# A change to a kernel

A Trainium2 kernel in raw Bass. Each change is traced through the code before it is run; then its result is given, and at the end why.

## The kernel

This version passes the check below. Parts that the changes do not touch are left out, as marked.

~~~python
from contextlib import ExitStack
import concourse.bass as bass
from concourse import mybir
P = 128
N = 3125
NT = -(-N // P)
NP = NT * P
D = 1024
KT = D // P
H = 4
C = D // H
E = 50000
EB = P
NB = -(-E // EB)
RING = 8
ITERS = -(-(NB + NT - 1) // RING)
VISITS = ITERS * RING
G = -(-VISITS // P)
VPAD = G * P
STEP = -(-VISITS // NT)
SPREAD = NT * STEP
AHEAD = 2
ROW1 = D + 4
NV = 10
BIG = float(2.0 ** 100)
SLOPE = 0.2
EPS = 1e-5
XP_BANKS = ((0, 1), (2, 3), (5, 6))
assert SPREAD <= VPAD and VISITS + AHEAD <= SPREAD and NT % 5 == 0
ALU = mybir.AluOpType
ACT = mybir.ActivationFunctionType
AX = mybir.AxisListType
# ... lines 33 to 35 left out
class Tally:
    def __init__(self, sem):
        self.sem, self.n, self.off, self.start = sem, 0, 0, 0
    def inc(self, ins):
        ins.then_inc(self.sem, 1)
        self.n += 1
    def value(self):
        return self.off + self.n
    def enter(self, i, per):
        self.off, self.start, self.per = i * per, self.n, per
    def leave(self, count):
        assert self.n - self.start == self.per, (self.n - self.start, self.per)
        self.off, self.n = 0, self.start + count * self.per
class Tile:
    def __init__(self, turn, slot):
        self.turn, self.at = turn, turn * 2 + slot
    def __add__(self, n):
        return self.at + n
    def __sub__(self, n):
        return self.at - n
    def __mul__(self, n):
        return self.at * n
def gnn_kernel(nc, xT, x, src_blocks, dst_blocks, w_blocks, W0, att_src, att_dst, bias0, W1, bias1, out):
    ctx = ExitStack()
    with ctx:
        def sb(name, shape, dt=F32):
            return ctx.enter_context(nc.sbuf_tensor(name, shape, dt))
        def sem(name):
            return ctx.enter_context(nc.semaphore(name))
        xp_dram = nc.dram_tensor("xp_rows", [NP, D], F32, kind="Internal").ap()
        as_dram = nc.dram_tensor("source_scores", [NP, H], F32, kind="Internal").ap()
        rel_dram = nc.dram_tensor("relative_dst", [VPAD, EB], BF16, kind="Internal").ap()
        x1_dram = nc.dram_tensor("x1_rows", [NP, ROW1], F32, kind="Internal").ap()
        psum = ctx.enter_context(nc.psum_tensor("psum", [P, 8, 512], F32))
        bank = [psum[:, i, :] for i in range(8)]
        def pair(b):
            return psum[:, 2 * b:2 * b + 2, :]
        sums = sb("sums", [P, NT * D])
        Wt = sb("Wt", [P, KT, D])
# ... lines 75 to 80 left out
        ident = sb("ident", [P, P])
        visit_no = sb("visit_no", [P, G])
# ... lines 83 to 92 left out
        def cut(tensor, at, n):
            return tensor[:, at:at + n]
        xT_flat = [cut(rows, b * D, D) for b in range(5)]
        xT_ring = [f.rearrange("p (k n) -> p k n", k=KT) for f in xT_flat]
        xp_stage = [cut(rows, (5 + b) * D, D) for b in range(2)]
        row_ring = [cut(rows, q * ROW1, ROW1) for q in range(RING)]
        x_in = [cut(rows, b * D, D) for b in range(2)]
        xp_in = [cut(rows, (2 + b) * D, D) for b in range(2)]
        mix = [cut(rows, (4 + b) * D, D) for b in range(2)]
        x1_out = [cut(rows, 6 * D + b * ROW1, ROW1) for b in range(2)]
# ... lines 103 to 108 left out
        spare = hots_flat[:, 2 * D:]
# ... lines 110 to 112 left out
        stats = [spare[:, 312 + b * 20:312 + b * 20 + 12] for b in range(2)]
        moments = [spare[:, 312 + b * 20 + 12:312 + b * 20 + 14] for b in range(2)]
        spread = [spare[:, 312 + b * 20 + 14:312 + b * 20 + 16] for b in range(2)]
        ones1 = spare[0:1, 352:352 + P]
        place = [0]
        def take(n):
            at = place[0]
            place[0] += n
            assert place[0] <= NT * D
            return cut(sums, at, n)
        def take3(a, b):
            return take(a * b).rearrange("p (a b) -> p a b", a=a)
# ... lines 125 to 131 left out
        seg = take(2 * H * G * EB).rearrange("p (a h g e) -> p a h g e", a=2, h=H, g=G)
# ... lines 133 to 140 left out
        late = place[0]
        wa = take3(KT, 2 * H)
# ... lines 143 to 168 left out
        zeros = take(P)
        near_tab = take(SPREAD * 3 * 2 * H // 2).bitcast(BF16)
        near_tab4 = near_tab.rearrange("p (u t k) -> p u t k", t=3, k=2 * H)
        tabT = carry_flat[0:NT, 0:2 * H * P]
        chosen = rst_flat[0:NT, 0:VPAD]
        tile_row = rst_flat[0:1, VPAD:2 * VPAD]
        print('PLACE',place[0],late,W2 if 0 else 0,NT*D)
        asT3 = asT.rearrange("p (u h) -> p u h", h=H)[:, RING:, :]
        seg_flat = seg.rearrange("p a h g e -> p (a h g e)")
        ends_i, ends_t, ends_f, endk = (seg_flat[:, n * 2 * NB:(n + 1) * 2 * NB] for n in range(4))
        ends_i, ends_t = ends_i.bitcast(I32), ends_t.bitcast(I32)
        span, ones_row = (seg_flat[:, n * NB:(n + 1) * NB] for n in (8, 9))
        ones_tiles = tip.rearrange("p a g h -> p (a g h)")[0:1, 0:NT]
        W2 = STEP * P // 2
# ... lines 183 to 191 left out
        def S(name):
            if name not in s:
                s[name] = sem(name)
            return s[name]
        for name in """vector_order vector_passed pool_order pool_passed consts ends_in W0_in att_in xT_in0 xT_in1 xT_in2 xT_in3 xT_in4
            xT_scored block_ends_ready block_ends_spread blocks_known blocks_in tiles_ready tiles_turned
            rel_clamped rel_stored rel_bc0 rel_bc1 rel_bc2 rel_bc3 rel_bc4 tile_row_ready tile_row_spread scores_turned chosen_ready visit_tab_done visit_tab_taken scratch_used sums_zero0 last_taken hotT_ready hotT_used
            spread_done spread_taken block_tips block_tips_turned tips_shifted tips_back wa_ready scores_out scores_stored
            edge_turned edge_taken src_index_ready xp_done xp_taken xp_copied xp_stored0 xp_stored1 W1_in
            index_copied scores_got0 scores_got1 source_scores_ready histo_ready histo_used histo_done histo_flags
# ... lines 202 to 211 left out
        def by_tiles(eng, body):
            with eng.Fori(0, NT // 2) as i:
                body(Tile(i, 0), 0)
                body(Tile(i, 1), 1)
            body(NT - 1, 0)
        def turn_of(j, b):
            return (j - b) // 2 if isinstance(j, int) else j.turn
        def ahead(eng, body):
            with eng.Fori(0, (NT - 3) // 2) as i:
                body(Tile(i, 0), 0)
                body(Tile(i, 1), 1)
            body(NT - 3, 0)
        def by_visits(eng, body):
            with eng.Fori(0, ITERS) as i:
                for k in range(RING):
                    body(i, k)
        def by_steps(eng, body):
            with eng.Fori(0, NT // 5) as i:
                for b in range(5):
                    body(i, b)
        def load_xT(eng, slots):
            with eng.Fori(0, NT // 5) as i:
                for b in slots:
                    eng.wait_ge(s["xT_scored"], i * 5 + b + 1)
                    eng.dma_start(xT_flat[b], xT[bass.ds(i * (5 * P) + b * P, P), :]).then_inc(s[f"xT_in{b}"], 16)
        block = ctx.enter_context(nc.Block())
        @block.sync
        def _(eng):
            with nc.allow_non_contiguous_dma(reason="two words of each block"):
                eng.dma_start(ends_i[0:1, 0:NB], dst_blocks[0:NB, 0:1].rearrange("b e -> e b")).then_inc(s["ends_in"], 16)
                eng.dma_start(ends_i[0:1, NB:2 * NB],
                              dst_blocks[0:NB, EB - 1:EB].rearrange("b e -> e b")).then_inc(s["ends_in"], 16)
            eng.dma_start(Wt[:, :, :], W0.rearrange("(k p) n -> p k n", p=P)).then_inc(s["W0_in"], 16)
            eng.dma_start(att[:, 0:H, :], att_src.unsqueeze(0).broadcast_to([P, H, C])).then_inc(s["att_in"], 16)
            eng.dma_start(att[:, H:2 * H, :], att_dst.unsqueeze(0).broadcast_to([P, H, C])).then_inc(s["att_in"], 16)
            load_xT(eng, (0, 2, 4))
            eng.wait_ge(s["rel_clamped"], 1)
            eng.dma_start(rel_dram.rearrange("(g s) e -> s g e", g=G), rel_c).then_inc(s["rel_stored"], 16)
            eng.wait_ge(s["rel_stored"], 16)
            flat = rel_dram.rearrange("s e -> (s e)").unsqueeze(0)
            for b in range(5):
                eng.wait_ge(s["xT_scored"], NT + b + 1)
                eng.dma_start(xT_flat[b], xT[b * P:(b + 1) * P, :]).then_inc(s[f"xT_in{b}"], 16)
            def load_rel(i, b):
                eng.wait_ge(s["hotT_ready"], i * 5 + b + (2 if b == 0 else 1))
                eng.dma_start(rel_bc[b % 2], flat[:, bass.ds(i * (5 * STEP * P) + b * STEP * P, STEP * P)]
                              .broadcast_to([P, STEP * P])).then_inc(s[f"rel_bc{b}"], 16)
            with eng.Fori(0, NT // 5 - 1) as i:
                for b in range(5):
                    load_rel(i, b)
                    eng.wait_ge(s["xp_done"], i * 10 + 2 * b + 2)
                    eng.dma_start(xT_flat[b], xT[bass.ds(i * (5 * P) + (5 + b) * P, P), :]).then_inc(s[f"xT_in{b}"], 16)
            for b in range(5):
                load_rel(NT // 5 - 1, b)
            eng.wait_ge(s["xp_done"], 2 * NT)
            eng.dma_start(Wt[:, :, :], W1.rearrange("(k p) n -> p k n", p=P)).then_inc(s["W1_in"], 16)
            eng.wait_ge(s["rows_used0"], RING + VISITS)
            eng.wait_ge(s["hot_ready0"], VISITS + AHEAD)
            eng.dma_start(bias_at[0:1, :], bias0.unsqueeze(0)).then_inc(s["bias0_in"], 16)
            def load_x(j, b):
                eng.wait_ge(s["x_free"], j + 1)
                eng.dma_start(x_in[b], x[bass.ds(j * P, P), :]).then_inc(s[f"x_in{b}"], 16)
                eng.dma_start(xp_in[b], xp_dram[bass.ds(j * P, P), :]).then_inc(s[f"x_in{b}"], 16)
            by_tiles(eng, load_x)
            eng.wait_ge(s["rows_used1"], RING + VISITS)
            eng.wait_ge(s["hot_ready1"], VISITS + AHEAD)
            eng.dma_start(bias_at, bias1.unsqueeze(0).broadcast_to([P, D])).then_inc(s["bias1_in"], 16)
            def load_x1(j, b):
                eng.wait_ge(s["x1_free"], j + 1)
                eng.dma_start(x1_in[b], x1_dram[bass.ds(j * P, P), 0:D]).then_inc(s[f"x1_in{b}"], 16)
            by_tiles(eng, load_x1)
        @block.gpsimd
        def _(eng):
            order = Tally(s["pool_order"])
            def passed(sem, value):
                eng.wait_ge(sem, value)
                eng.sem_inc(s["pool_passed"], 1)
# ... lines 289 to 291 left out
            for g in range(G):
                off = bass.IndirectOffsetOnAxis(ap=block_i[:, g:g + 1], axis=0)
                for to, dram in ((dst_i, dst_blocks), (src_i, src_blocks), (w_f, w_blocks)):
                    gp.indirect_dma_start(to[:, g, :], None, dram, off).then_inc(s["blocks_in"], 16)
            eng.wait_ge(s["src_index_ready"], 1)
            eng.wait_ge(s["scores_stored"], 16)
            def gather_scores(half, i, first):
                if not first:
                    passed(s[f"scores_got{half}"], i * 64)
                    order.inc(gp.tensor_copy(asT[:, bass.ds(i * (RING * H) + half * 4 * H, 4 * H)], stage[half]))
                order.inc(gp.tensor_copy(idx[:, half * 4:half * 4 + 4], srcT[:, bass.ds(i * RING + half * 4, 4)]))
                passed(order.sem, order.value())
                for q in range(4):
                    gp.indirect_dma_start(stage[half][:, q * H:(q + 1) * H], None, as_dram,
                                          bass.IndirectOffsetOnAxis(ap=idx[:, half * 4 + q:half * 4 + q + 1], axis=0)) \
                        .then_inc(s[f"scores_got{half}"], 16)
# ... lines 308 to 314 left out
            for half in range(2):
                eng.wait_ge(s[f"scores_got{half}"], 64 * ITERS)
                gp.tensor_copy(asT[:, ITERS * RING * H + half * 4 * H:ITERS * RING * H + half * 4 * H + 4 * H],
                               stage[half]).then_inc(s["source_scores_ready"], 1)
            def gather_rows(layer, table, width):
                def visits(i, k):
                    passed(s[f"rows_used{layer}"], i * RING + k + 2)
                    order.inc(gp.tensor_copy(idx[:, k:k + 2], srcT[:, bass.ds(i * RING + k, 2)]))
                    passed(order.sem, order.value())
                    for q in (k, k + 1):
                        gp.indirect_dma_start(row_ring[q][:, 0:width], None, table,
                                              bass.IndirectOffsetOnAxis(ap=idx[:, q:q + 1], axis=0)) \
                            .then_inc(s[f"rows_in{q}"], 16)
# ... lines 328 to 335 left out
            def store_x1(j, b):
                eng.wait_ge(s["sums_read"], j + 3)
                gp.tensor_copy(sums[:, bass.ds(j * D, D)], zero1[:, :].broadcast_to([P, D])).then_inc(s["sums_zero1"], 1)
                eng.wait_ge(s["x1_ready"], j + 1)
                gp.dma_start(x1_dram[bass.ds(j * P, P), :], x1_out[b]).then_inc(s[f"x1_stored{b}"], 16)
            by_tiles(eng, store_x1)
            eng.wait_ge(s["x1_stored0"], 16 * (NT - NT // 2))
            eng.wait_ge(s["x1_stored1"], 16 * (NT // 2))
            gather_rows(1, x1_dram, ROW1)
            def store_out(j, b):
                eng.wait_ge(s["out_ready"], j + 1)
                gp.dma_start(out[bass.ds(j * P, P), :], mix[b]).then_inc(s[f"out_stored{b}"], 16)
            with eng.Fori(0, NT // 2) as i:
                store_out(i * 2, 0)
                store_out(i * 2 + 1, 1)
            eng.wait_ge(s["out_ready"], NT)
            gp.dma_start(out[(NT - 1) * P:N, :], mix[0][0:N - (NT - 1) * P, :]).then_inc(s["out_stored0"], 16)
            eng.wait_ge(s["out_stored0"], 16 * (NT - NT // 2))
            eng.wait_ge(s["out_stored1"], 16 * (NT // 2))
        @block.tensor
        def _(eng):
# ... lines 357 to 376 left out
            for n, item in enumerate((src_f, rel_f, w_f, brk[:, 1])):
                for g in range(G):
                    ins = pe.transpose(bank[(0, 1, 3, 6)[n]][:, g * P:(g + 1) * P], item[:, g, :], ident[:, :])
                ins.then_inc(s["edge_taken"], 1)
            eng.wait_ge(s["wa_ready"], KT * 2 * H)
            with eng.Fori(0, NT // 5) as i:
                for b in range(5):
                    eng.wait_ge(s[f"xT_in{b}"], i * 16 + 16)
                    for k in range(KT):
                        ins = pe.matmul(bank[5][:, bass.ds(i * (5 * 2 * H) + b * 2 * H, 2 * H)], xT_ring[b][:, k, :],
                                        wa[:, k, :], start=(k == 0), stop=(k == KT - 1))
                    ins.then_inc(s["xT_scored"], 1)
            eng.wait_ge(s["tile_row_ready"], 1)
            pe.matmul(bank[2][0:NT, 0:VPAD], ones_tiles[0:1, 0:NT], tile_row, start=True, stop=True) \
                .then_inc(s["tile_row_spread"], 1)
            eng.wait_ge(s["scores_out"], 1)
            for k in range(2 * H):
                ins = pe.transpose(bank[k // 4][0:NT, (k % 4) * P:(k % 4 + 1) * P], tabv[:, :, k], ident[:, :])
            ins.then_inc(s["scores_turned"], 1)
            eng.wait_ge(s["chosen_ready"], 2)
            for k in range(2 * H):
                pe.matmul(bank[k][:, 0:SPREAD], tabT[:, k * P:(k + 1) * P], chosen[:, 0:SPREAD], start=True, stop=True) \
                    .then_inc(s["visit_tab_done"], 1)
            eng.wait_ge(s["visit_tab_taken"], 2 * H)
            eng.wait_ge(s["histo_flags"], 1)
            pe.matmul(bank[4][:, 0:4 * NT], zeros, zeros[:, 0:4 * NT], start=True, stop=False, skip_group_check=True)
            def project(i, b):
                eng.wait_ge(s[f"xT_in{b}"], i * 16 + 16 * (NT // 5) + 16)
                for c in range(2):
# ... lines 406 to 409 left out
                    ins.then_inc(s["xp_done"], 1)
                eng.wait_ge(s["hotT_ready"], i * 5 + b + 3)
                eng.wait_ge(s["spread_taken"], i * 5 + b + 1)
                for u in range(STEP):
# ... lines 414 to 422 left out
            by_steps(eng, project)
            pe.matmul(bank[4][:, 0:4 * NT], zeros, zeros[:, 0:4 * NT], start=False, stop=True,
                      skip_group_check=True).then_inc(s["histo_done"], 1)
            eng.wait_ge(s["source_scores_ready"], 2)
            eng.wait_ge(s["xp_taken"], 4 + 2 * NT)
            for h in range(H):
                for g in range(G):
                    ins = pe.transpose(bank[h][:, g * P:(g + 1) * P], asT3[:, g * P:(g + 1) * P, h], ident[:, :])
                ins.then_inc(s["as_turned"], 1)
            eng.wait_ge(s["first_scan"], 1)
            for side in range(2):
# ... lines 434 to 448 left out
            def carry_rows(layer):
                def visit(i, k):
                    b = k % 2
                    eng.wait_ge(s[f"scaled_a{layer}"], i * RING + k + 1)
                    eng.wait_ge(s[f"sums_taken{layer}"], i * RING + k + 1)
                    eng.wait_ge(s[f"rows_in{k}"], i * 16 + 16 * ITERS * layer + 16)
                    if layer == 0:
# ... lines 456 to 470 left out
            def self_loop(j, b):
                eng.wait_ge(s["diag_ready"], j + 1)
                eng.wait_ge(s[f"x_in{b}"], turn_of(j, b) * 32 + 32)
                eng.wait_ge(s["sums_read"], j + 1)
                for c in range(2):
                    pe.matmul(psum[:, 2 * b + c, :], ones1, bias_at[0:1, c * 512:(c + 1) * 512], start=True, stop=False,
                              skip_group_check=True)
                    for h in (2 * c, 2 * c + 1):
                        ins = pe.matmul(psum[:, 2 * b + c, (h % 2) * C:(h % 2 + 1) * C], diag[b][:, h * P:(h + 1) * P],
                                        xp_in[b][:, h * C:(h + 1) * C], start=False, stop=True, skip_group_check=True)
                ins.then_inc(s["mixed"], 1)
            by_tiles(eng, self_loop)
            carry_rows(1)
            eng.wait_ge(s["W1_in"], 16)
            eng.wait_ge(s["sums_taken1"], 2 + VISITS)
            def turn_sums(j, b):
                eng.wait_ge(s["agg_ready"], j + 1)
                if not (isinstance(j, int) and j == 0):
                    eng.wait_ge(s["aggT_ready"], j)
                for k in range(KT):
                    ins = pe.transpose(psum[:, 4 + k // 4, (k % 4) * P:(k % 4 + 1) * P], agg[b][:, k * P:(k + 1) * P],
                                       ident[:, :])
                ins.then_inc(s["agg_turned"], 1)
            def product(j, b):
                eng.wait_ge(s["aggT_ready"], j + 1)
                eng.wait_ge(s["product_taken"], j + 1)
                for c in range(2):
                    for k in range(KT):
                        ins = pe.matmul(psum[:, 2 * b + c, :], aggT[b][:, k, :], Wt[:, k, c * 512:(c + 1) * 512],
                                        start=(k == 0), stop=(k == KT - 1))
                ins.then_inc(s["product_ready"], 1)
# ... lines 502 to 506 left out
        @block.scalar
        def _(eng):
            load_xT(eng, (1, 3))
            eng.wait_ge(s["scores_out"], 1)
            with nc.allow_non_contiguous_dma(reason="four scores per node"):
                a.dma_start(as_dram.rearrange("(j p) h -> p j h", p=P), tabv[:, :, 0:H]).then_inc(s["scores_stored"], 16)
            eng.wait_ge(s["scores_turned"], 1)
            for c in range(2):
                ins = a.copy(tabT[:, c * 512:(c + 1) * 512], bank[c][0:NT, :])
            ins.then_inc(s["chosen_ready"], 1)
            for k in range(2 * H):
                eng.wait_ge(s["visit_tab_done"], k + 1)
                a.copy(visit_tab[:, :, k], bank[k][:, 0:SPREAD]).then_inc(s["visit_tab_taken"], 1)
            def take_xp(i, b, first):
                slot = b % 2
                if not (first and b < 2):
                    eng.wait_ge(s[f"xp_stored{slot}"], (i * 3 + b // 2) * 16 if slot == 0 else (i * 2 + b // 2) * 16)
                for c in range(2):
                    eng.wait_ge(s["xp_done"], i * 10 + b * 2 + c + 1)
                    a.copy(xp_stage[slot][:, c * 512:(c + 1) * 512], bank[XP_BANKS[b % 3][c]][:, :]).then_inc(s["xp_taken"], 1)
                eng.wait_ge(s["xp_taken"], 4 + i * 10 + b * 2 + 2)
                a.dma_start(xp_dram[bass.ds(i * (5 * P) + b * P, P), :], xp_stage[slot]).then_inc(s[f"xp_stored{slot}"], 16)
# ... lines 529 to 540 left out
            eng.wait_ge(s["exp_out"], 1)
            eng.wait_ge(s["scratch_used"], 1)
            a.copy(sums[:, late // 2:late], zero1[:, :].broadcast_to([P, late - late // 2])).then_inc(s["sums_zero0"], 1)
            def scale0(i, k):
                eng.wait_ge(s["hot_ready0"], i * RING + k + 1)
                for h in range(H):
                    ins = a.activation(hots[:, k % 4, (1 + h) * P:(2 + h) * P], hots[:, k % 4, 0:P], ACT.Copy,
                                       scale=vals[:, bass.ds(i * (RING * NV) + k * NV + h, 1)])
                ins.then_inc(s["scaled_a0"], 1)
            by_visits(eng, scale0)
            eng.wait_ge(s["self_in"], 1)
            a.activation(t_self, t_self, ACT.Exp, scale=-1.0).then_inc(s["self_out"], 1)
            eng.wait_ge(s["dst_sq_in"], 1)
            a.activation(mix[1][:, 0:2 * NT], mix[1][:, 0:2 * NT], ACT.Sqrt).then_inc(s["dst_sq_out"], 1)
            eng.wait_ge(s["self_ready"], 1)
            def make_diag(j, b):
                eng.wait_ge(s["mixed"], j + 1)
                for h in range(H):
                    ins = a.activation(diag[b][:, h * P:(h + 1) * P], ident[:, :], ACT.Copy,
                                       scale=c_self[:, bass.ds(j * H + h, 1)])
                ins.then_inc(s["diag_ready"], 1)
            def deviate(layer):
                def one(j, b):
                    eng.wait_ge(s[f"variance{layer}"], j + 1)
                    a.activation(spread[b][:, 1:2], spread[b][:, 0:1], ACT.Sqrt).then_inc(s[f"deviation{layer}"], 1)
                return one
            make_diag(0, 0)
            with eng.Fori(0, NT // 2) as i:
                make_diag(i * 2 + 1, 1)
                deviate(0)(i * 2, 0)
                make_diag(i * 2 + 2, 0)
                deviate(0)(i * 2 + 1, 1)
            deviate(0)(NT - 1, 0)
            def scale1(i, k):
                eng.wait_ge(s["hot_ready1"], i * RING + k + 1)
                eng.wait_ge(s[f"rows_in{k}"], i * 16 + 16 * ITERS + 16)
                ins = a.activation(hots[:, k % 4, P:2 * P], hots[:, k % 4, 0:P], ACT.Copy, scale=row_ring[k][:, D:D + 1])
                ins.then_inc(s["scaled_a1"], 1)
            by_visits(eng, scale1)
            def scale_sums(j, b):
                if not (isinstance(j, int) and j < 2):
                    eng.wait_ge(s["agg_turned"], j - 1)
                a.activation(agg[b], sums[:, bass.ds(j * D, D)], ACT.Copy, scale=fdst[:, bass.ds(j + 0, 1)]) \
                    .then_inc(s["agg_ready"], 1)
            def take_turned(j, b):
                eng.wait_ge(s["agg_turned"], j + 1)
                if not (isinstance(j, int) and j < 2):
                    eng.wait_ge(s["product_ready"], j - 1)
                a.copy(aggT[b].rearrange("p k n -> p (k n)"), psum[:, 4:6, :].rearrange("p c n -> p (c n)")) \
                    .then_inc(s["aggT_ready"], 1)
# ... lines 591 to 598 left out
        def _(eng):
            order = Tally(s["vector_order"])
            def then(ins):
                order.inc(ins)
                eng.wait_ge(order.sem, order.value())
            eng.sem_inc(s["xT_scored"], 5)
            eng.sem_inc(s["hotT_ready"], 2)
# ... lines 606 to 608 left out
            for layer in range(2):
                eng.sem_inc(s[f"rows_used{layer}"], RING)
                eng.sem_inc(s[f"sums_taken{layer}"], 2)
            for name in ("x_free", "mixed", "sums_read", "product_taken", "x1_free"):
                eng.sem_inc(s[name], 2)
            v.memset(zero1[:, :], 0.0)
            eng.wait_ge(s["consts"], 2)
# ... lines 616 to 650 left out
            v.tensor_copy(tile_of[:, :], bank[2][0:1, 0:VPAD]).then_inc(s["tile_row_ready"], 1)
# ... lines 652 to 666 left out
            v.tensor_scalar(rel_c, rel_f, -1.0, float(P), ALU.max, ALU.min).then_inc(s["rel_clamped"], 1)
            v.tensor_tensor(brk[:, 0, :, 1:EB], dst_f[:, :, 1:EB], dst_f[:, :, 0:EB - 1], ALU.not_equal)
            v.tensor_tensor(brk[:, 1, :, 0:EB - 1], dst_f[:, :, 1:EB], dst_f[:, :, 0:EB - 1], ALU.not_equal)
            eng.wait_ge(s["block_tips_turned"], 1)
            v.tensor_copy(shift[0:2, 1:VPAD + 1], bank[7][0:2, 0:VPAD]).then_inc(s["tips_shifted"], 1)
            eng.wait_ge(s["tips_back"], 1)
            then(v.tensor_copy(near, bank[4][:, 0:4 * G].rearrange("p (a g k) -> p a g k", a=2, g=G)))
# ... lines 674 to 684 left out
            eng.sem_inc(s["last_taken"], 1)
# ... lines 686 to 697 left out
            v.tensor_copy(w_part[:, 2, :], wok).then_inc(s["histo_flags"], 1)
            eng.wait_ge(s["histo_flags"], 1)
            eng.wait_ge(s["tile_row_spread"], 1)
            v.tensor_scalar(chosen, bank[2][0:NT, 0:VPAD], visit_no[0:NT, 0:1], None, ALU.is_equal) \
                .then_inc(s["chosen_ready"], 1)
            eng.wait_ge(s["xT_scored"], 5 + NT)
            then(v.tensor_copy(tab[:, :], bank[5][:, 0:NT * 2 * H]))
            eng.sem_inc(s["scores_out"], 1)
            eng.wait_ge(s["visit_tab_taken"], 2 * H)
            for part in range(3):
                then(v.tensor_copy(near_tab4[:, :, part, :], visit_tab))
# ... lines 709 to 712 left out
            def spread_step(i, b):
                u0, slot = i * (5 * STEP) + b * STEP, b % 2
                eng.wait_ge(s[f"rel_bc{b}"], i * 16 + 16)
                eng.wait_ge(s["spread_taken"], i * 5 + b + 1)
                v.tensor_scalar(hotT[slot], rel_bc[slot], visit_no[:, 0:1], None, ALU.is_equal).then_inc(s["hotT_ready"], 1)
                eng.wait_ge(s["histo_used"], i * 5 + b + (2 if b == 0 else 1))
                for u in range(STEP):
                    v.tensor_scalar(lo_hot[slot][:, u * P:(u + 1) * P], iota_b, lo_f[:, bass.ds(u0 + u, 1)], None,
# ... lines 721 to 753 left out
            eng.wait_ge(s["factors_out"], 1)
            then(v.tensor_tensor(hist_f[:, 2 * NT:3 * NT], hist_f[:, 0:NT], hist_f[:, NT:2 * NT], ALU.mult))
            then(v.reciprocal(fsrc[:, :], hist_f[:, 2 * NT:3 * NT]))
            eng.wait_ge(s["as_turned"], H)
            def scan(side, h, g, first):
                o, p_, d_ = seg[:, side, h, g, :], pen[:, side, g, :], bank[h][:, g * EB:(g + 1) * EB]
                if side:
                    o, p_, d_ = o[:, ::-1], p_[:, ::-1], d_[:, ::-1]
                return v.tensor_tensor_scan(o, p_, d_, -BIG if first else seed[:, side, g, h:h + 1], ALU.add, ALU.max)
            for side in range(2):
                for h in range(H):
                    for g in range(G):
                        ins = scan(side, h, g, True)
            then(ins)
            for side in range(2):
# ... lines 769 to 780 left out
            for h in range(H):
# ... lines 782 to 784 left out
                then(ins)
                v.tensor_tensor(seg[:, 0, h], seg[:, 0, h], seg[:, 1, h], ALU.max).then_inc(s["seg_ready"], 1)
            eng.wait_ge(s["seg_ready"], H)
            mm = seg_flat[:, H * G * EB:H * G * EB + SPREAD * H].rearrange("p (u h) -> p u h", h=H)
# ... lines 789 to 802 left out
            eng.sem_inc(s["scratch_used"], 1)
            then(v.memset(sums[:, 0:late // 2], 0.0))
            eng.wait_ge(s["sums_zero0"], 1)
            def build(layer, i, k):
                eng.wait_ge(s[f"rows_used{layer}"], i * RING + k + RING - 3)
                u = i * RING + k
                if layer == 0:
                    ins = v.tensor_scalar(hots[:, k % 4, 0:P], iota_f[:, :], relT[:, bass.ds(u, 1)], None, ALU.is_equal)
                else:
                    ins = v.tensor_scalar(hots[:, k % 4, 0:P], iota_f[:, :], relT[:, bass.ds(u, 1)],
                                          vals[:, bass.ds(u * NV + 2 * H, 1)], ALU.is_equal, ALU.mult)
                ins.then_inc(s[f"hot_ready{layer}"], 1)
            def take_sums(layer, i, k):
                n = i * RING + k
                j = eng.value_load(tile_of[0:1, bass.ds(n, 1)], min_val=0, max_val=NT - 1)
                eng.wait_ge(s[f"rows_used{layer}"], n + RING + 1)
                eng.wait_ge(s[f"sums_taken{layer}"], n + 2)
                to = sums[:, bass.ds(j * D, D)]
                ins = v.tensor_tensor(to, to, pair(k % 2).rearrange("p c n -> p (c n)"), ALU.add)
                if layer == 0:
                    to = nodesum[:, bass.ds(j * NV, NV)]
                    ins = v.tensor_tensor(to, to, bank[4 + k % 2][:, 0:NV], ALU.add)
                ins.then_inc(s[f"sums_taken{layer}"], 1)
            def edge_loop(layer):
                for k in range(AHEAD):
                    build(layer, 0, k)
                with eng.Fori(0, ITERS) as i:
                    for k in range(RING):
                        build(layer, i, k + AHEAD)
                        take_sums(layer, i, k)
                eng.wait_ge(s[f"sums_taken{layer}"], 2 + VISITS)
# ... lines 834 to 849 left out
            v.tensor_scalar(sq[:, 0:NT], nodev[:, :, NV - 1], 1.0, None, ALU.max)
            v.tensor_tensor(sq[:, NT:2 * NT], nodev[:, :, 2 * H], fdst[:, :], ALU.add).then_inc(s["dst_sq_in"], 1)
            eng.wait_ge(s["self_out"], 1)
            then(v.tensor_tensor(rv, nodev[:, :, 0:H], tv, ALU.add))
# ... lines 854 to 856 left out
            then(v.tensor_tensor(sq[:, 0:NT], sq[:, 0:NT], sq[:, NT:2 * NT], ALU.mult))
            then(v.reciprocal(fdst[:, :], sq[:, 0:NT]))
            eng.sem_inc(s["self_ready"], 1)
            def normalize(layer, j, b, to):
                for c in range(2):
                    ins = v.bn_stats(stats[b][:, c * 6:(c + 1) * 6], mix[b][:, c * 512:(c + 1) * 512])
                then(ins)
                eng.sem_inc(s["vector_passed"], 1)
                then(v.bn_aggr(moments[b], stats[b]))
                v.tensor_scalar(spread[b][:, 0:1], moments[b][:, 1:2], EPS, None, ALU.add).then_inc(s[f"variance{layer}"], 1)
                eng.wait_ge(s[f"deviation{layer}"], j + 1)
                then(v.reciprocal(spread[b][:, 0:1], spread[b][:, 1:2]))
                return v.tensor_scalar(to, mix[b], moments[b][:, 0:1], spread[b][:, 0:1], ALU.subtract, ALU.mult)
            def finish0(j, b, first=False):
                eng.wait_ge(s["mixed"], j + 3)
                for h in range(H):
                    ins = v.scalar_tensor_tensor(mix[b][:, h * C:(h + 1) * C], sums[:, bass.ds(j * D + h * C, C)],
                                                 r_self[:, bass.ds(j * H + h, 1)],
                                                 psum[:, 2 * b + h // 2, (h % 2) * C:(h % 2 + 1) * C], ALU.mult, ALU.add)
                ins.then_inc(s["sums_read"], 1)
                eng.wait_ge(s["sums_read"], j + 3)
                then(v.scalar_tensor_tensor(mix[b], mix[b], 0.0, x_in[b], ALU.max, ALU.add))
                if not first:
                    eng.wait_ge(s[f"x1_stored{b}"], turn_of(j, b) * 16)
                v.tensor_copy(x1_out[b][:, D:D + 1], fsrc[:, bass.ds(j + 0, 1)])
                normalize(0, j, b, x1_out[b][:, 0:D]).then_inc(s["x1_ready"], 1)
                eng.wait_ge(s["x1_ready"], j + 1)
                eng.sem_inc(s["x_free"], 1)
            def tiles_with_first(finish, per):
                finish(0, 0, True)
                finish(1, 1, True)
                with eng.Fori(1, NT // 2) as i:
                    order.enter(i - 1, 2 * per)
                    finish(Tile(i, 0), 0)
                    finish(Tile(i, 1), 1)
                    order.leave(NT // 2 - 1)
                finish(NT - 1, 0)
            for b in range(2):
                v.memset(x1_out[b][:, D:], 0.0)
            tiles_with_first(finish0, 4)
            edge_loop(1)
            def finish1(j, b, first=False):
                eng.wait_ge(s["product_ready"], j + 1)
                if not first:
                    eng.wait_ge(s[f"out_stored{b}"], turn_of(j, b) * 16)
                v.tensor_tensor(mix[b], pair(b).rearrange("p c n -> p (c n)"), bias_at, ALU.add) \
                    .then_inc(s["product_taken"], 1)
                eng.wait_ge(s["product_taken"], j + 3)
                eng.wait_ge(s[f"x1_in{b}"], turn_of(j, b) * 16 + 16)
                then(v.scalar_tensor_tensor(mix[b], mix[b], 0.0, x1_in[b], ALU.max, ALU.add))
                eng.sem_inc(s["x1_free"], 1)
                normalize(1, j, b, mix[b]).then_inc(s["out_ready"], 1)
            eng.wait_ge(s["bias1_in"], 16)
            tiles_with_first(finish1, 4)
def kernel(x, src, dst, edge_weight, L0_gnn_W, L0_gnn_att_src, L0_gnn_att_dst, L0_gnn_bias, L1_gnn_W, L1_gnn_b):
    import numpy as np
    import concourse.bacc as bacc
    from concourse.bass_utils import run_bass_kernel_spmd
    x = np.asarray(x)
    xpad = np.zeros((NP, D), x.dtype)
    xpad[:N] = x
    def blocks(v, fill):
        v = np.asarray(v)
        b = np.full(((NB + 1) * EB,), fill, v.dtype)
        b[:E] = v
        return b.reshape(NB + 1, EB)
    arrays = {
        "xT": np.ascontiguousarray(xpad.reshape(NT, P, KT, P).transpose(0, 3, 2, 1)).reshape(NT * P, D), "x": xpad,
        "src_blocks": blocks(src, NP - 1), "dst_blocks": blocks(dst, NP - 1), "w_blocks": blocks(edge_weight, 1),
        "W0": np.asarray(L0_gnn_W), "att_src": np.asarray(L0_gnn_att_src), "att_dst": np.asarray(L0_gnn_att_dst),
        "bias0": np.asarray(L0_gnn_bias), "W1": np.asarray(L1_gnn_W), "bias1": np.asarray(L1_gnn_b),
    }
    nc = bacc.Bacc("TRN2", target_bir_lowering=False, num_devices=1)
    args = {n: nc.dram_tensor(n, v.shape, mybir.dt.from_np(v.dtype), kind="ExternalInput").ap() for n, v in arrays.items()}
    out = nc.dram_tensor("out", (N, D), F32, kind="ExternalOutput").ap()
    gnn_kernel(nc, **args, out=out)
    r = run_bass_kernel_spmd(nc, [arrays], core_ids=[0])
    return r.results[0]["out"]
~~~

## The check

Each version is built for the chip and then run in the instruction-level simulator with its race detector on. The run must end, and the outputs must be finite and agree with the reference within bounds. A version can fail by a data race, a semaphore race, a deadlock, NaN or inf, wrong values, a read of memory that it has not written, or a refusal by the build. The simulator fills memory that was never written with NaN and refuses most reads of bytes that still belong to an earlier tile.

## Change 1, to the kernel above

~~~diff
--- before.py
+++ after.py
@@ -68,6 +68,7 @@
         x1_dram = nc.dram_tensor("x1_rows", [NP, ROW1], F32, kind="Internal").ap()
         psum = ctx.enter_context(nc.psum_tensor("psum", [P, 8, 512], F32))
         bank = [psum[:, i, :] for i in range(8)]
+        psum_flat = psum[:, :, :].rearrange("p b n -> p (b n)")
         def pair(b):
             return psum[:, 2 * b:2 * b + 2, :]
         sums = sb("sums", [P, NT * D])
@@ -114,6 +115,7 @@
         moments = [spare[:, 312 + b * 20 + 12:312 + b * 20 + 14] for b in range(2)]
         spread = [spare[:, 312 + b * 20 + 14:312 + b * 20 + 16] for b in range(2)]
         ones1 = spare[0:1, 352:352 + P]
+        shifted = [spare[:, 480 + b:481 + b] for b in range(2)]
         place = [0]
         def take(n):
             at = place[0]
@@ -169,10 +171,10 @@
         zeros = take(P)
         near_tab = take(SPREAD * 3 * 2 * H // 2).bitcast(BF16)
         near_tab4 = near_tab.rearrange("p (u t k) -> p u t k", t=3, k=2 * H)
+        score_rows = near_tab.bitcast(F32)[0:2 * H, 0:NP]
         tabT = carry_flat[0:NT, 0:2 * H * P]
         chosen = rst_flat[0:NT, 0:VPAD]
         tile_row = rst_flat[0:1, VPAD:2 * VPAD]
-        print('PLACE',place[0],late,W2 if 0 else 0,NT*D)
         asT3 = asT.rearrange("p (u h) -> p u h", h=H)[:, RING:, :]
         seg_flat = seg.rearrange("p a h g e -> p (a h g e)")
         ends_i, ends_t, ends_f, endk = (seg_flat[:, n * 2 * NB:(n + 1) * 2 * NB] for n in range(4))
@@ -195,7 +197,7 @@
             return s[name]
         for name in """vector_order vector_passed pool_order pool_passed consts ends_in W0_in att_in xT_in0 xT_in1 xT_in2 xT_in3 xT_in4
             xT_scored block_ends_ready block_ends_spread blocks_known blocks_in tiles_ready tiles_turned
-            rel_clamped rel_stored rel_bc0 rel_bc1 rel_bc2 rel_bc3 rel_bc4 tile_row_ready tile_row_spread scores_turned chosen_ready visit_tab_done visit_tab_taken scratch_used sums_zero0 last_taken hotT_ready hotT_used
+            rel_clamped rel_stored rel_bc0 rel_bc1 rel_bc2 rel_bc3 rel_bc4 tile_row_ready tile_row_spread scores_turned chosen_ready visit_tab_done visit_tab_taken scratch_used score_rows_taken scores_in_columns scores_kept normal_ready sums_zero0 last_taken hotT_ready hotT_used
             spread_done spread_taken block_tips block_tips_turned tips_shifted tips_back wa_ready scores_out scores_stored
             edge_turned edge_taken src_index_ready xp_done xp_taken xp_copied xp_stored0 xp_stored1 W1_in
             index_copied scores_got0 scores_got1 source_scores_ready histo_ready histo_used histo_done histo_flags
@@ -301,6 +303,8 @@
                     order.inc(gp.tensor_copy(asT[:, bass.ds(i * (RING * H) + half * 4 * H, 4 * H)], stage[half]))
                 order.inc(gp.tensor_copy(idx[:, half * 4:half * 4 + 4], srcT[:, bass.ds(i * RING + half * 4, 4)]))
                 passed(order.sem, order.value())
+                if not first:
+                    eng.sem_inc(s["scores_kept"], 1)
                 for q in range(4):
                     gp.indirect_dma_start(stage[half][:, q * H:(q + 1) * H], None, as_dram,
                                           bass.IndirectOffsetOnAxis(ap=idx[:, half * 4 + q:half * 4 + q + 1], axis=0)) \
@@ -336,7 +340,7 @@
             def store_x1(j, b):
                 eng.wait_ge(s["sums_read"], j + 3)
                 gp.tensor_copy(sums[:, bass.ds(j * D, D)], zero1[:, :].broadcast_to([P, D])).then_inc(s["sums_zero1"], 1)
-                eng.wait_ge(s["x1_ready"], j + 1)
+                eng.wait_ge(s["x1_ready"], j + 3)
                 gp.dma_start(x1_dram[bass.ds(j * P, P), :], x1_out[b]).then_inc(s[f"x1_stored{b}"], 16)
             by_tiles(eng, store_x1)
             eng.wait_ge(s["x1_stored0"], 16 * (NT - NT // 2))
@@ -379,16 +383,22 @@
                     ins = pe.transpose(bank[(0, 1, 3, 6)[n]][:, g * P:(g + 1) * P], item[:, g, :], ident[:, :])
                 ins.then_inc(s["edge_taken"], 1)
             eng.wait_ge(s["wa_ready"], KT * 2 * H)
+            eng.wait_ge(s["last_taken"], 1)
             with eng.Fori(0, NT // 5) as i:
                 for b in range(5):
                     eng.wait_ge(s[f"xT_in{b}"], i * 16 + 16)
                     for k in range(KT):
-                        ins = pe.matmul(bank[5][:, bass.ds(i * (5 * 2 * H) + b * 2 * H, 2 * H)], xT_ring[b][:, k, :],
-                                        wa[:, k, :], start=(k == 0), stop=(k == KT - 1))
+                        ins = pe.matmul(psum_flat[0:2 * H, bass.ds(i * (5 * P) + b * P, P)], wa[:, k, :],
+                                        xT_ring[b][:, k, :], start=(k == 0), stop=(k == KT - 1))
                     ins.then_inc(s["xT_scored"], 1)
             eng.wait_ge(s["tile_row_ready"], 1)
-            pe.matmul(bank[2][0:NT, 0:VPAD], ones_tiles[0:1, 0:NT], tile_row, start=True, stop=True) \
+            pe.matmul(bank[7][0:NT, 0:VPAD], ones_tiles[0:1, 0:NT], tile_row, start=True, stop=True) \
                 .then_inc(s["tile_row_spread"], 1)
+            eng.wait_ge(s["score_rows_taken"], 2)
+            for j in range(NT):
+                ins = pe.transpose(bank[5][:, j * 2 * H:(j + 1) * 2 * H], score_rows[:, j * P:(j + 1) * P],
+                                   ident[0:2 * H, 0:2 * H])
+            ins.then_inc(s["scores_in_columns"], 1)
             eng.wait_ge(s["scores_out"], 1)
             for k in range(2 * H):
                 ins = pe.transpose(bank[k // 4][0:NT, (k % 4) * P:(k % 4 + 1) * P], tabv[:, :, k], ident[:, :])
@@ -423,11 +433,14 @@
             by_steps(eng, project)
             pe.matmul(bank[4][:, 0:4 * NT], zeros, zeros[:, 0:4 * NT], start=False, stop=True,
                       skip_group_check=True).then_inc(s["histo_done"], 1)
-            eng.wait_ge(s["source_scores_ready"], 2)
             eng.wait_ge(s["xp_taken"], 4 + 2 * NT)
-            for h in range(H):
-                for g in range(G):
-                    ins = pe.transpose(bank[h][:, g * P:(g + 1) * P], asT3[:, g * P:(g + 1) * P, h], ident[:, :])
+            for g in range(G):
+                if g < G - 1:
+                    eng.wait_ge(s["scores_kept"], 2 * P * (g + 1) // RING)
+                else:
+                    eng.wait_ge(s["source_scores_ready"], 2)
+                for h in range(H):
+                    ins = pe.transpose(bank[g][:, h * P:(h + 1) * P], asT3[:, g * P:(g + 1) * P, h], ident[:, :])
                 ins.then_inc(s["as_turned"], 1)
             eng.wait_ge(s["first_scan"], 1)
             for side in range(2):
@@ -507,6 +520,8 @@
         @block.scalar
         def _(eng):
             load_xT(eng, (1, 3))
+            eng.wait_ge(s["xT_scored"], 5 + NT)
+            a.copy(score_rows[:, 3 * 512:], psum_flat[0:2 * H, 3 * 512:NP]).then_inc(s["score_rows_taken"], 1)
             eng.wait_ge(s["scores_out"], 1)
             with nc.allow_non_contiguous_dma(reason="four scores per node"):
                 a.dma_start(as_dram.rearrange("(j p) h -> p j h", p=P), tabv[:, :, 0:H]).then_inc(s["scores_stored"], 16)
@@ -564,13 +579,21 @@
                     eng.wait_ge(s[f"variance{layer}"], j + 1)
                     a.activation(spread[b][:, 1:2], spread[b][:, 0:1], ACT.Sqrt).then_inc(s[f"deviation{layer}"], 1)
                 return one
+            def apply_norm(j, b):
+                eng.wait_ge(s["normal_ready"], j + 1)
+                a.activation(x1_out[b][:, 0:D], mix[b], ACT.Identity, bias=shifted[b], scale=spread[b][:, 0:1]) \
+                    .then_inc(s["x1_ready"], 1)
             make_diag(0, 0)
+            make_diag(1, 1)
+            deviate(0)(0, 0)
             with eng.Fori(0, NT // 2) as i:
-                make_diag(i * 2 + 1, 1)
-                deviate(0)(i * 2, 0)
                 make_diag(i * 2 + 2, 0)
                 deviate(0)(i * 2 + 1, 1)
-            deviate(0)(NT - 1, 0)
+                apply_norm(i * 2, 0)
+                make_diag(i * 2 + 3, 1)
+                deviate(0)(i * 2 + 2, 0)
+                apply_norm(i * 2 + 1, 1)
+            apply_norm(NT - 1, 0)
             def scale1(i, k):
                 eng.wait_ge(s["hot_ready1"], i * RING + k + 1)
                 eng.wait_ge(s[f"rows_in{k}"], i * 16 + 16 * ITERS + 16)
@@ -609,7 +632,7 @@
             for layer in range(2):
                 eng.sem_inc(s[f"rows_used{layer}"], RING)
                 eng.sem_inc(s[f"sums_taken{layer}"], 2)
-            for name in ("x_free", "mixed", "sums_read", "product_taken", "x1_free"):
+            for name in ("x_free", "mixed", "sums_read", "product_taken", "x1_free", "x1_ready"):
                 eng.sem_inc(s[name], 2)
             v.memset(zero1[:, :], 0.0)
             eng.wait_ge(s["consts"], 2)
@@ -698,9 +721,11 @@
             v.tensor_copy(w_part[:, 2, :], wok).then_inc(s["histo_flags"], 1)
             eng.wait_ge(s["histo_flags"], 1)
             eng.wait_ge(s["tile_row_spread"], 1)
-            v.tensor_scalar(chosen, bank[2][0:NT, 0:VPAD], visit_no[0:NT, 0:1], None, ALU.is_equal) \
+            v.tensor_scalar(chosen, bank[7][0:NT, 0:VPAD], visit_no[0:NT, 0:1], None, ALU.is_equal) \
                 .then_inc(s["chosen_ready"], 1)
             eng.wait_ge(s["xT_scored"], 5 + NT)
+            v.tensor_copy(score_rows[:, 0:3 * 512], psum_flat[0:2 * H, 0:3 * 512]).then_inc(s["score_rows_taken"], 1)
+            eng.wait_ge(s["scores_in_columns"], 1)
             then(v.tensor_copy(tab[:, :], bank[5][:, 0:NT * 2 * H]))
             eng.sem_inc(s["scores_out"], 1)
             eng.wait_ge(s["visit_tab_taken"], 2 * H)
@@ -754,15 +779,15 @@
             eng.wait_ge(s["factors_out"], 1)
             then(v.tensor_tensor(hist_f[:, 2 * NT:3 * NT], hist_f[:, 0:NT], hist_f[:, NT:2 * NT], ALU.mult))
             then(v.reciprocal(fsrc[:, :], hist_f[:, 2 * NT:3 * NT]))
-            eng.wait_ge(s["as_turned"], H)
             def scan(side, h, g, first):
-                o, p_, d_ = seg[:, side, h, g, :], pen[:, side, g, :], bank[h][:, g * EB:(g + 1) * EB]
+                o, p_, d_ = seg[:, side, h, g, :], pen[:, side, g, :], bank[g][:, h * EB:(h + 1) * EB]
                 if side:
                     o, p_, d_ = o[:, ::-1], p_[:, ::-1], d_[:, ::-1]
                 return v.tensor_tensor_scan(o, p_, d_, -BIG if first else seed[:, side, g, h:h + 1], ALU.add, ALU.max)
-            for side in range(2):
-                for h in range(H):
-                    for g in range(G):
+            for g in range(G):
+                eng.wait_ge(s["as_turned"], g + 1)
+                for side in range(2):
+                    for h in range(H):
                         ins = scan(side, h, g, True)
             then(ins)
             for side in range(2):
@@ -857,31 +882,55 @@
             then(v.tensor_tensor(sq[:, 0:NT], sq[:, 0:NT], sq[:, NT:2 * NT], ALU.mult))
             then(v.reciprocal(fdst[:, :], sq[:, 0:NT]))
             eng.sem_inc(s["self_ready"], 1)
-            def normalize(layer, j, b, to):
+            def normalize(j, b, to):
                 for c in range(2):
                     ins = v.bn_stats(stats[b][:, c * 6:(c + 1) * 6], mix[b][:, c * 512:(c + 1) * 512])
                 then(ins)
                 eng.sem_inc(s["vector_passed"], 1)
                 then(v.bn_aggr(moments[b], stats[b]))
-                v.tensor_scalar(spread[b][:, 0:1], moments[b][:, 1:2], EPS, None, ALU.add).then_inc(s[f"variance{layer}"], 1)
-                eng.wait_ge(s[f"deviation{layer}"], j + 1)
+                v.tensor_scalar(spread[b][:, 0:1], moments[b][:, 1:2], EPS, None, ALU.add).then_inc(s["variance1"], 1)
+                eng.wait_ge(s["deviation1"], j + 1)
                 then(v.reciprocal(spread[b][:, 0:1], spread[b][:, 1:2]))
                 return v.tensor_scalar(to, mix[b], moments[b][:, 0:1], spread[b][:, 0:1], ALU.subtract, ALU.mult)
-            def finish0(j, b, first=False):
+            def mix0(j, b):
                 eng.wait_ge(s["mixed"], j + 3)
+                eng.wait_ge(s["x1_ready"], j + 1)
                 for h in range(H):
                     ins = v.scalar_tensor_tensor(mix[b][:, h * C:(h + 1) * C], sums[:, bass.ds(j * D + h * C, C)],
                                                  r_self[:, bass.ds(j * H + h, 1)],
                                                  psum[:, 2 * b + h // 2, (h % 2) * C:(h % 2 + 1) * C], ALU.mult, ALU.add)
                 ins.then_inc(s["sums_read"], 1)
                 eng.wait_ge(s["sums_read"], j + 3)
-                then(v.scalar_tensor_tensor(mix[b], mix[b], 0.0, x_in[b], ALU.max, ALU.add))
+                v.scalar_tensor_tensor(mix[b], mix[b], 0.0, x_in[b], ALU.max, ALU.add).then_inc(s["x_free"], 1)
+                eng.wait_ge(s["x_free"], j + 3)
+                for c in range(2):
+                    ins = v.bn_stats(stats[b][:, c * 6:(c + 1) * 6], mix[b][:, c * 512:(c + 1) * 512])
+                then(ins)
+                eng.sem_inc(s["vector_passed"], 1)
+                then(v.bn_aggr(moments[b], stats[b]))
+                v.tensor_scalar(spread[b][:, 0:1], moments[b][:, 1:2], EPS, None, ALU.add).then_inc(s["variance0"], 1)
+            def norm0(j, b, first=False):
                 if not first:
                     eng.wait_ge(s[f"x1_stored{b}"], turn_of(j, b) * 16)
                 v.tensor_copy(x1_out[b][:, D:D + 1], fsrc[:, bass.ds(j + 0, 1)])
-                normalize(0, j, b, x1_out[b][:, 0:D]).then_inc(s["x1_ready"], 1)
-                eng.wait_ge(s["x1_ready"], j + 1)
-                eng.sem_inc(s["x_free"], 1)
+                eng.wait_ge(s["deviation0"], j + 1)
+                then(v.reciprocal(spread[b][:, 0:1], spread[b][:, 1:2]))
+                v.scalar_tensor_tensor(shifted[b], moments[b][:, 0:1], -1.0, spread[b][:, 0:1], ALU.mult, ALU.mult) \
+                    .then_inc(s["normal_ready"], 1)
+            def tiles0():
+                mix0(0, 0)
+                mix0(1, 1)
+                norm0(0, 0, True)
+                mix0(2, 0)
+                norm0(1, 1, True)
+                with eng.Fori(1, NT // 2) as i:
+                    order.enter(i - 1, 6)
+                    mix0(i * 2 + 1, 1)
+                    norm0(Tile(i, 0), 0)
+                    mix0(i * 2 + 2, 0)
+                    norm0(Tile(i, 1), 1)
+                    order.leave(NT // 2 - 1)
+                norm0(NT - 1, 0)
             def tiles_with_first(finish, per):
                 finish(0, 0, True)
                 finish(1, 1, True)
@@ -893,7 +942,8 @@
                 finish(NT - 1, 0)
             for b in range(2):
                 v.memset(x1_out[b][:, D:], 0.0)
-            tiles_with_first(finish0, 4)
+            tiles0()
+            eng.wait_ge(s["diag_ready"], NT + 1)
             edge_loop(1)
             def finish1(j, b, first=False):
                 eng.wait_ge(s["product_ready"], j + 1)
@@ -905,7 +955,7 @@
                 eng.wait_ge(s[f"x1_in{b}"], turn_of(j, b) * 16 + 16)
                 then(v.scalar_tensor_tensor(mix[b], mix[b], 0.0, x1_in[b], ALU.max, ALU.add))
                 eng.sem_inc(s["x1_free"], 1)
-                normalize(1, j, b, mix[b]).then_inc(s["out_ready"], 1)
+                normalize(j, b, mix[b]).then_inc(s["out_ready"], 1)
             eng.wait_ge(s["bias1_in"], 16)
             tiles_with_first(finish1, 4)
 def kernel(x, src, dst, edge_weight, L0_gnn_W, L0_gnn_att_src, L0_gnn_att_dst, L0_gnn_bias, L1_gnn_W, L1_gnn_b):
~~~

### Trace

1. Hunks in order.
 - `psum_flat`: flat view of the eight banks.
 - `shifted`: spare columns 480 and 481.
 - `score_rows`: F32 view of `near_tab`, [8, 3200]; a print goes.
 - Semaphores `score_rows_taken`, `scores_in_columns`, `scores_kept`, `normal_ready`.
 - Pool: `scores_kept` increments; `store_x1` waits `x1_ready` at j + 3.
 - PE: new `last_taken` wait, transposed scoring product into banks 0 to 6, tile row moved to bank 7, 25 transposes into bank 5, `as_turned` per g.
 - Scalar: copy of `score_rows`; `apply_norm`; diag/deviate order, one extra diag.
 - Vector: `x1_ready` preload, `chosen` from bank 7, `score_rows` copy, scans by g, `mix0`/`norm0`/`tiles0`, `diag_ready` wait.

2. Constants: NT = 25, NP = 3200, NB = 391, ITERS = 52, VISITS = 416, G = 4, VPAD = 512, STEP = 17, SPREAD = 425. `near_tab` takes 425·12 = 5100 F32 columns, so 3200 fit.

3. Scoring product: `psum_flat[0:2 * H, bass.ds(i * (5 * P) + b * P, P)]` with stationary `wa[:, k, :]` [128, 8] and moving xT [128, 128] gives [8, 128]. Trip i=0,b=0 writes columns 0..127; i=2,b=2 starts at 1536 (bank 3); i=4,b=4 writes 3072..3199 (bank 6). Blocks of 128 never cross a bank. Does a later `start` hurt an earlier block? The Trainium skill's PSUM page says it clears bits and not data, and each earlier group is already complete. Data stay.

4. Are banks 0 to 6 free then? Edge transposes sat in banks 0, 1, 3, 6, `near` came from bank 4 and `tile_of` from bank 2. Vector reads `tile_of` and `near` before `eng.sem_inc(s["last_taken"], 1)`, and PE now waits for it. Some edge reads lie in left-out lines; the printed order puts the increment after the visible ones.

5. Can the new wait deadlock? Scoring now needs `last_taken`. Sync and scalar both stall in `load_xT` until scoring moves. Vector before `last_taken` needs PE tips and edge transposes, which PE issues earlier, and the W0 and att loads, which sync issues earlier. Scalar computes nothing before its `load_xT`, and its next work waited for `scores_out`, later on Vector. No printed cycle.

6. Taking the rows: `xT_scored` reaches 5 + 25 = 30. Scalar copies 1536..3199 (banks 3 to 6), Vector 0..1535 (banks 0 to 2): disjoint banks and disjoint SBUF columns. PE waits for 2, then transposes [8,128] with an 8×8 identity into bank 5, columns 8j..8j+7, last 192..199. All 3200 columns are written before that read. Bank 5's scalar read is finished by the same wait.
 Meanwhile PE writes bank 7, which neither copy touches. `near_tab4` overwrites the rows only after `scores_in_columns`. `tab` is copied from bank 5 before `scores_out`, and `chosen` is read from bank 7 before `chosen_ready` reaches 2; only then do the visit matmuls fill all eight banks.

7. `scores_kept`: trip i copies the stage at asT units 8i..8i+7, and `asT3` drops the first 8, so both halves of trips 1..i give asT3 units 0..8i-1. Group g needs i = 16(g+1), that is 32(g+1) increments; the code waits 2·128·(g+1)//8 = 32, 64, 96. The increment follows `passed(order.sem, order.value())`, so the copy has completed. If every trip 1..51 runs as the signature indicates (the loop is left out), the total is 102. The last group keeps `source_scores_ready`.

8. Scan layout: PE writes `bank[g][:, h * P:...]`, and scan reads `bank[g][:, h * EB:...]`, EB = P. `as_turned` still ends at 4 because G = H. Vector reads bank g while PE writes bank g+1: no collision.
 Could the left-out PE lines write banks 0 to 3 after a partial `seg_ready`, while later heads still scan? `seg_ready` is incremented per head and each bank now holds all heads. The consuming PE lines are left out, so this stays a risk without a printed failure.

9. `tiles0` counts: `mix0` has two `then` calls and `norm0` one, so a trip has 2·3 = 6, matching `order.enter(i - 1, 6)`. The loop i=1..11 mixes 3..24 and norms 2..23; `norm0(24)` ends it. `turn_of(24, 0)` = 12, and slot 0 stores tiles 0,2..22: twelve.

10. First trips. Scalar: diag 0, diag 1, dev 0, then diag 2 (mixed 3), dev 1, apply 0, diag 3, dev 2, apply 1. Vector: mix 0, mix 1, norm 0 (dev 0), mix 2, which needs `mixed` 5 (self_loop 2, diag 2) and `x1_ready` 3 (apply 0). Apply 0 needs dev 1, from mix 1, and norm 0: both precede. Dev 2 needs mix 2; apply 1 needs norm 1 (dev 1). Mix 3 needs diag 3 and apply 1. A middle trip repeats this. The last: diag 25 waits `mixed` 26, i.e. self_loop 23, already met. No wait is circular.

11. Reuse. `mix0(j)` waits `x1_ready` j+1, i.e. apply j-2, so `mix[b]`, `spread[b]` and `shifted[b]` are free. `norm0` waits `x1_stored` before `normal_ready`, so `apply_norm` does not overwrite a row in flight. Column D is written by Vector before the `normal_ready` instruction. Store waits j+3, which is apply j. `x_free` now follows the last read of `x_in`, while `mixed` has covered `xp_in`. The stage from bn_aggr to variance keeps its `then`.
 The preload of `x1_ready` comes long before scalar's first increment, through `normal_ready`.

12. `shifted` at 480 and 481: `ones1` ends at 480, and hots of 4·5·128 = 2560 columns leaves spare 512. Scalar's `scale1` in slot 3 touches spare 0..127 only. The bias is one value per partition, and the Trainium skill's ScalarE page gives `func(scale * in + bias)` with per-partition operands: x·r - m·r, as required.

13. Extra diag: at i=11 `make_diag(i * 2 + 3, 1)` is j = 25 and reads `c_self` columns 100..103, four past 25·4. Its allocation is left out. The product is never used: self_loop ends at 24. `eng.wait_ge(s["diag_ready"], NT + 1)` expects exactly 26 and holds off `edge_loop(1)` from rewriting hots. Whether columns 100..103 are legal and written is undecided on the printed lines.

14. Layer 1: `normalize` keeps `variance1` and `deviation1`; `finish1` has its four `then` calls. gather_rows(1) overwrites `mix` only after `x1_stored`, which follows apply 24.

15. Weighing: no printed line gives a certain fault. The riskiest new access is the j = 25 read of `c_self`, possibly out of bounds; next is the by-g bank layout against unseen `seg_ready` users. The large new PSUM write into banks 0 to 6 is closed by `eng.wait_ge(s["last_taken"], 1)`. The forecast is a pass, with those two reservations.

Verdict before the run: it passes the check (chance of passing: 64 in 100).

### Result

The version passed the check.

## Why change 1 passed

A near version failed with a data race:

~~~text
PsumBankConflict: PSUM bank conflict (core 0): DVE READ(psum) and the earlier PE WRITE(psum) both use PSUM bank 0, partitions 0-31, and nothing orders them: the earlier instruction is PE instruction #1533 and engine DVE is only synchronized with PE instructions through #1532.
Prior Instruction I-1748 :  PE Matmult wait:S[scores_kept]>=64 out=[dt.float32@psum_set+128:[[4096, 128], [1, 128]]] in=[dt.float32@ident_set:[[128, 128], [1, 128]], dt.float32@sums_set+5480:[[25600, 128], [4, 128]]] start_tensor_calc=True stop_tensor_calc=True is_transpose=True tile_size=(128, 128) tile_position=(0, 0) 
[cut]
~~~

From that version to this one:

~~~diff
--- before.py
+++ after.py
@@ -441,5 +441,5 @@
                     eng.wait_ge(s["source_scores_ready"], 2)
                 for h in range(H):
-                    ins = pe.transpose(bank[h][:, g * P:(g + 1) * P], asT3[:, g * P:(g + 1) * P, h], ident[:, :])
+                    ins = pe.transpose(bank[g][:, h * P:(h + 1) * P], asT3[:, g * P:(g + 1) * P, h], ident[:, :])
                 ins.then_inc(s["as_turned"], 1)
             eng.wait_ge(s["first_scan"], 1)
@@ -781,5 +781,5 @@
             then(v.reciprocal(fsrc[:, :], hist_f[:, 2 * NT:3 * NT]))
             def scan(side, h, g, first):
-                o, p_, d_ = seg[:, side, h, g, :], pen[:, side, g, :], bank[h][:, g * EB:(g + 1) * EB]
+                o, p_, d_ = seg[:, side, h, g, :], pen[:, side, g, :], bank[g][:, h * EB:(h + 1) * EB]
                 if side:
                     o, p_, d_ = o[:, ::-1], p_[:, ::-1], d_[:, ::-1]
~~~

The easiest place to break is the score transposes, now overlapped with the scans. The old kernel used `bank[h]` for both, protected by `eng.wait_ge(s["as_turned"], H)`: no scan began until all the transposes were done. The change drops that for `eng.wait_ge(s["as_turned"], g + 1)`, so Vector scans group 0 while PE transposes later groups.

What keeps this right is one bank per group: PE writes `bank[g][:, h * P:(h + 1) * P]` and `scan` reads `bank[g][:, h * EB:(h + 1) * EB]`. With g + 1 increments, bank g is complete, and PE's remaining transposes go to higher banks.

The near version kept `bank[h]` with columns by g in both places (hunks 1 and 2). Its message names PE instruction #1533, a transpose waiting `S[scores_kept]>=64`, the g = 1 threshold, writing bank 0, so h = 0. Vector was synchronized only through #1532; that this is the last g = 0 transpose, and that the reader is a g = 0 scan of head 0, is likely, since the reading instruction is not printed. The columns differ, but the bank is shared.

The deciding rule is in the message and in the Trainium skill's PSUM page: guard PSUM by bank and quadrant, not by address. That page says such overlap raises an error on trn2. No chip run was made of either version.

The trace in hindsight. The forecast was right. Step 8 decided it: PE writes `bank[g]`, `scan` reads `bank[g]`, and Vector reads bank g while PE writes a later one, which is the pair the near run shows colliding under the other layout. Step 8's worry about unseen `seg_ready` users, step 13's read of four columns past 100 in `c_self`, and step 7's total of 102 rested on left-out lines. Step 12's size of 2560 columns for hots also assumed a shape not printed. The pass settles these only for the simulator's checks.

To carry over. When a wait for all of a set of PSUM writes is replaced by one wait per group, check that the groups still being written lie in other banks than the group being read; disjoint columns of one bank are not enough.
